# Earlier softplus and decay activations in the input projection, and later, split setup waits in the scan stage

A Trainium2 kernel in raw Bass, reviewed for correctness before it was run.

## The reference

~~~python
import numpy as np
import jax
import jax.numpy as jnp
def _softmax(x, axis=-1):
    return jax.nn.softmax(x, axis=axis)
def _gelu(x):
    return jax.nn.gelu(x, approximate=True)
def _silu(x):
    return jax.nn.silu(x)
def _sigmoid(x):
    return jax.nn.sigmoid(x)
def _layernorm(x, axis=-1, eps=1e-05):
    m = jnp.mean(x, axis=axis, keepdims=True)
    v = jnp.var(x, axis=axis, keepdims=True)
    return (x - m) / jnp.sqrt(v + eps)
def _scatter_add(tgt, idx, src, axis=0):
    return tgt.at[idx].add(src)
def _segment_sum(src, seg, n):
    return jax.ops.segment_sum(src, seg, n)
kernel_name = 'mk_macaron_d1_jaxref_r8_ff24c4'
def setup_inputs(seed: int=0):
    np.random.seed(seed)
    _w = jnp.asarray
    def _L0_attn_setup():
        import jax, jax.numpy as jnp
        import numpy as np
        from jax import lax
        BATCH = 2
        SEQ = 256
        HID = 256
        EXPAND = 2
        INTER = EXPAND * HID
        HEADS = 64
        PDIM = INTER // HEADS
        NSTATE = 128
        G = 1
        HPG = HEADS // G
        KCONV = 4
        GTS = G * NSTATE
        CONV_DIM = INTER + 2 * GTS
        PROJ_DIM = 2 * INTER + 2 * GTS + HEADS
        EPS = 1e-05
        MUP = (0.25, 0.5, 0.5, 0.5, 1.0)
        def _mup_vector():
            return jnp.concatenate([jnp.full((INTER,), MUP[0], jnp.float32), jnp.full((INTER,), MUP[1], jnp.float32), jnp.full((GTS,), MUP[2], jnp.float32), jnp.full((GTS,), MUP[3], jnp.float32), jnp.full((HEADS,), MUP[4], jnp.float32)])
        def _forward(hidden_states, in_proj_w, conv_w, conv_b, A_log, D, dt_bias, norm_w, out_proj_w):
            b, l, _ = hidden_states.shape
            proj = hidden_states @ in_proj_w * _mup_vector()
            z = proj[..., :INTER]
            xBC = proj[..., INTER:INTER + CONV_DIM]
            dt = proj[..., INTER + CONV_DIM:]
            xBC_cl = jnp.swapaxes(xBC, 1, 2)
            conv = lax.conv_general_dilated(xBC_cl, conv_w[:, None, :], window_strides=(1,), padding=((KCONV - 1, 0),), feature_group_count=CONV_DIM)
            xBC = jax.nn.silu(jnp.swapaxes(conv + conv_b[None, :, None], 1, 2))
            x = xBC[..., :INTER].reshape(b, l, G, HPG, PDIM)
            Bm = xBC[..., INTER:INTER + GTS].reshape(b, l, G, NSTATE)
            Cm = xBC[..., INTER + GTS:].reshape(b, l, G, NSTATE)
            dt = jax.nn.softplus(dt + dt_bias)
            A = -jnp.exp(A_log)
            dA = jnp.exp(dt * A).reshape(b, l, G, HPG)
            dtx = dt.reshape(b, l, G, HPG)[..., None] * x
            def step(state, inp):
                dA_t, dtx_t, B_t, C_t = inp
                state = state * dA_t[..., None, None] + jnp.einsum('bgcp,bgn->bgcpn', dtx_t, B_t)
                y_t = jnp.einsum('bgn,bgcpn->bgcp', C_t, state)
                return (state, y_t)
            inputs = (jnp.moveaxis(dA, 1, 0), jnp.moveaxis(dtx, 1, 0), jnp.moveaxis(Bm, 1, 0), jnp.moveaxis(Cm, 1, 0))
            state0 = jnp.zeros((b, G, HPG, PDIM, NSTATE), hidden_states.dtype)
            _, ys = lax.scan(step, state0, inputs)
            y = jnp.moveaxis(ys, 0, 1) + D.reshape(1, 1, G, HPG, 1) * x
            y = y.reshape(b, l, INTER)
            yg = y.reshape(b, l, G, INTER // G)
            var = jnp.mean(jnp.square(yg), axis=-1, keepdims=True)
            yn = (yg * lax.rsqrt(var + EPS)).reshape(b, l, INTER) * norm_w
            out = yn * jax.nn.silu(z)
            return out @ out_proj_w
        key = jax.random.key(seed)
        ks = jax.random.split(key, 8)
        hidden_states = jax.random.normal(ks[0], (BATCH, SEQ, HID), jnp.float32)
        in_proj_w = jax.random.normal(ks[1], (HID, PROJ_DIM), jnp.float32) * 0.02
        conv_w = jax.random.normal(ks[2], (CONV_DIM, KCONV), jnp.float32) * 0.2
        conv_b = jnp.zeros((CONV_DIM,), jnp.float32)
        A_log = jnp.log(jnp.arange(1, HEADS + 1, dtype=jnp.float32))
        D = jnp.ones((HEADS,), jnp.float32)
        dt_bias = jax.random.uniform(ks[3], (HEADS,), jnp.float32)
        norm_w = jnp.ones((INTER,), jnp.float32)
        out_proj_w = jax.random.normal(ks[4], (INTER, HID), jnp.float32) * 0.02
        return dict(hidden_states=hidden_states, in_proj_w=in_proj_w, conv_w=conv_w, conv_b=conv_b, A_log=A_log, D=D, dt_bias=dt_bias, norm_w=norm_w, out_proj_w=out_proj_w)
    _L0_attn_in = _L0_attn_setup()
    def _L0_ffn_setup():
        import jax, jax.numpy as jnp
        import numpy as np
        HIDDEN = 256
        INTER = 688
        LUT_SIZE = 16
        def _ghost_linear(x, idx, lut):
            w = lut[idx]
            return jnp.einsum('bsh,oh->bso', x, w)
        key = jax.random.key(seed)
        k_x, k_lut, k_g, k_u, k_d = jax.random.split(key, 5)
        x = jax.random.normal(k_x, (2, 512, HIDDEN), dtype=jnp.float32)
        lut = jax.random.normal(k_lut, (LUT_SIZE,), dtype=jnp.float32) * 0.02
        gate_idx = jax.random.randint(k_g, (INTER, HIDDEN), 0, LUT_SIZE, dtype=jnp.int32)
        up_idx = jax.random.randint(k_u, (INTER, HIDDEN), 0, LUT_SIZE, dtype=jnp.int32)
        down_idx = jax.random.randint(k_d, (HIDDEN, INTER), 0, LUT_SIZE, dtype=jnp.int32)
        return {'x': x, 'lut': lut, 'gate_idx': gate_idx, 'up_idx': up_idx, 'down_idx': down_idx}
    _L0_ffn_in = _L0_ffn_setup()
    _d = {'L0_attn_hidden_states': _L0_attn_in['hidden_states'], 'L0_attn_in_proj_w': _L0_attn_in['in_proj_w'], 'L0_attn_conv_w': _L0_attn_in['conv_w'], 'L0_attn_conv_b': _L0_attn_in['conv_b'], 'L0_attn_A_log': _L0_attn_in['A_log'], 'L0_attn_D': _L0_attn_in['D'], 'L0_attn_dt_bias': _L0_attn_in['dt_bias'], 'L0_attn_norm_w': _L0_attn_in['norm_w'], 'L0_attn_out_proj_w': _L0_attn_in['out_proj_w'], 'L0_ffn_lut': _L0_ffn_in['lut'], 'L0_ffn_gate_idx': _L0_ffn_in['gate_idx'], 'L0_ffn_up_idx': _L0_ffn_in['up_idx'], 'L0_ffn_down_idx': _L0_ffn_in['down_idx']}
    _x0 = _d['L0_attn_hidden_states']
    _d['L0_attn_hidden_states'] = jax.random.normal(jax.random.fold_in(jax.random.key(seed), 1), (1, 2048, 256), dtype=_x0.dtype)
    del _x0
    return _d
def reference(L0_attn_hidden_states, L0_attn_in_proj_w, L0_attn_conv_w, L0_attn_conv_b, L0_attn_A_log, L0_attn_D, L0_attn_dt_bias, L0_attn_norm_w, L0_attn_out_proj_w, L0_ffn_lut, L0_ffn_gate_idx, L0_ffn_up_idx, L0_ffn_down_idx):
    def _L0_attn_ref(hidden_states, in_proj_w, conv_w, conv_b, A_log, D, dt_bias, norm_w, out_proj_w):
        import jax, jax.numpy as jnp
        import numpy as np
        from jax import lax
        BATCH = 2
        SEQ = 256
        HID = 256
        EXPAND = 2
        INTER = EXPAND * HID
        HEADS = 64
        PDIM = INTER // HEADS
        NSTATE = 128
        G = 1
        HPG = HEADS // G
        KCONV = 4
        GTS = G * NSTATE
        CONV_DIM = INTER + 2 * GTS
        PROJ_DIM = 2 * INTER + 2 * GTS + HEADS
        EPS = 1e-05
        MUP = (0.25, 0.5, 0.5, 0.5, 1.0)
        def _mup_vector():
            return jnp.concatenate([jnp.full((INTER,), MUP[0], jnp.float32), jnp.full((INTER,), MUP[1], jnp.float32), jnp.full((GTS,), MUP[2], jnp.float32), jnp.full((GTS,), MUP[3], jnp.float32), jnp.full((HEADS,), MUP[4], jnp.float32)])
        def _forward(hidden_states, in_proj_w, conv_w, conv_b, A_log, D, dt_bias, norm_w, out_proj_w):
            b, l, _ = hidden_states.shape
            proj = hidden_states @ in_proj_w * _mup_vector()
            z = proj[..., :INTER]
            xBC = proj[..., INTER:INTER + CONV_DIM]
            dt = proj[..., INTER + CONV_DIM:]
            xBC_cl = jnp.swapaxes(xBC, 1, 2)
            conv = lax.conv_general_dilated(xBC_cl, conv_w[:, None, :], window_strides=(1,), padding=((KCONV - 1, 0),), feature_group_count=CONV_DIM)
            xBC = jax.nn.silu(jnp.swapaxes(conv + conv_b[None, :, None], 1, 2))
            x = xBC[..., :INTER].reshape(b, l, G, HPG, PDIM)
            Bm = xBC[..., INTER:INTER + GTS].reshape(b, l, G, NSTATE)
            Cm = xBC[..., INTER + GTS:].reshape(b, l, G, NSTATE)
            dt = jax.nn.softplus(dt + dt_bias)
            A = -jnp.exp(A_log)
            dA = jnp.exp(dt * A).reshape(b, l, G, HPG)
            dtx = dt.reshape(b, l, G, HPG)[..., None] * x
            def step(state, inp):
                dA_t, dtx_t, B_t, C_t = inp
                state = state * dA_t[..., None, None] + jnp.einsum('bgcp,bgn->bgcpn', dtx_t, B_t)
                y_t = jnp.einsum('bgn,bgcpn->bgcp', C_t, state)
                return (state, y_t)
            inputs = (jnp.moveaxis(dA, 1, 0), jnp.moveaxis(dtx, 1, 0), jnp.moveaxis(Bm, 1, 0), jnp.moveaxis(Cm, 1, 0))
            state0 = jnp.zeros((b, G, HPG, PDIM, NSTATE), hidden_states.dtype)
            _, ys = lax.scan(step, state0, inputs)
            y = jnp.moveaxis(ys, 0, 1) + D.reshape(1, 1, G, HPG, 1) * x
            y = y.reshape(b, l, INTER)
            yg = y.reshape(b, l, G, INTER // G)
            var = jnp.mean(jnp.square(yg), axis=-1, keepdims=True)
            yn = (yg * lax.rsqrt(var + EPS)).reshape(b, l, INTER) * norm_w
            out = yn * jax.nn.silu(z)
            return out @ out_proj_w
        return _forward(hidden_states, in_proj_w, conv_w, conv_b, A_log, D, dt_bias, norm_w, out_proj_w)
    def _L0_ffn_ref(x, lut, gate_idx, up_idx, down_idx):
        import jax, jax.numpy as jnp
        import numpy as np
        HIDDEN = 256
        INTER = 688
        LUT_SIZE = 16
        def _ghost_linear(x, idx, lut):
            w = lut[idx]
            return jnp.einsum('bsh,oh->bso', x, w)
        gate = _ghost_linear(x, gate_idx, lut)
        up = _ghost_linear(x, up_idx, lut)
        h = jax.nn.silu(gate) * up
        return _ghost_linear(h, down_idx, lut)
    x = L0_attn_hidden_states
    x = x + 0.5 * _L0_ffn_ref(_layernorm(x, axis=-1), L0_ffn_lut, L0_ffn_gate_idx, L0_ffn_up_idx, L0_ffn_down_idx)
    x = x + _L0_attn_ref(_layernorm(x, axis=-1), L0_attn_in_proj_w, L0_attn_conv_w, L0_attn_conv_b, L0_attn_A_log, L0_attn_D, L0_attn_dt_bias, L0_attn_norm_w, L0_attn_out_proj_w)
    x = x + 0.5 * _L0_ffn_ref(_layernorm(x, axis=-1), L0_ffn_lut, L0_ffn_gate_idx, L0_ffn_up_idx, L0_ffn_down_idx)
    return x
_drawn_inputs = setup_inputs
def setup_inputs(seed=0):
    import zlib
    import numpy as np
    out = dict(_drawn_inputs(seed))
    spreads = {'L0_attn_conv_b': (0.0, 0.442), 'L0_attn_D': (1.0, 0.6), 'L0_attn_norm_w': (1.0, 0.6)}
    factors = {'L0_attn_in_proj_w': 3.021,
     'L0_attn_conv_w': 5.586,
     'L0_attn_A_log': 8.0,
     'L0_attn_dt_bias': 8.0,
     'L0_attn_out_proj_w': 3.012}
    for name, (base, spread) in spreads.items():
        noise = np.random.default_rng([zlib.crc32(name.encode()), seed]).standard_normal(out[name].shape)
        drawn = base * np.exp(spread * noise) if base else spread * noise
        out[name] = jnp.asarray(drawn.astype(out[name].dtype))
    for name, factor in factors.items():
        out[name] = (out[name] * factor).astype(out[name].dtype)
    return out
~~~

## The kernel before

This version passed the check below.

Parts that the change does not touch are left out, as marked.

~~~python
from contextlib import ExitStack
import concourse.bass as bass
from concourse import mybir
F32 = mybir.dt.float32
F32R = mybir.dt.float32r
I32 = mybir.dt.int32
ALU = mybir.AluOpType
ACT = mybir.ActivationFunctionType
P = 128
L = 2048
HID = 256
KC = HID // P
TILES = L // P
GT = 4
GROUPS = TILES // GT
GN = GT * P
FF = 688
FCH = 6
FLAST = FF - 5 * P
LUT = 16
INTER = 512
HEADS = 64
PD = INTER // HEADS
NS = 128
KCONV = 4
CONV = INTER + 2 * NS
PROJ = 2 * INTER + 2 * NS + HEADS
PCH = 11
XCH = CONV // P
Q = 32
NB = P // Q
BLOCKS = L // Q
HG = 16
EPS = 1e-5
MUP_Z, MUP_X = 0.25, 0.5
GUC = 11
# ... lines 37 to 40 left out
def build_weights(nc, T, A, norm):
    with ExitStack() as ctx:
        sb = lambda n, s, d=F32: ctx.enter_context(nc.sbuf_tensor(n, s, d))
        sem = lambda n: ctx.enter_context(nc.semaphore(n))
# ... lines 45 to 52 left out
        bank = [ctx.enter_context(nc.psum_tensor(f"look{b}", [P, 2, 2, P], F32)) for b in range(2)]
# ... lines 54 to 59 left out
        DOWN = [(m, 2 * P * j, min(2 * P, FF - 2 * P * j), [(f, min(P, FF - P * f)) for f in (2 * j, 2 * j + 1)])
# ... lines 61 to 116 left out
        def _(dve):
# ... lines 118 to 124 left out
            for k in range(LUT):
                for hl, part in enumerate((lut_h, lut_l)):
                    dve.tensor_scalar(diag[:, k, hl, :], T["ident"][:, :], part[:, k:k + 1].bitcast(F32), None,
                                      ALU.mult).then_inc(diag_ok, 1)
                dve.tensor_scalar(mask[0][:, k, :], gu_idx[:, 0, :], float(k), None, ALU.is_equal
                                  ).then_inc(mask_ok, 1)
            def masks(b, src, n, unit):
                dve.wait_ge(prod_ok, unit + 1)
                for k in range(LUT):
                    dve.tensor_scalar(mask[b][:, k, 0:n], src, float(k), None, ALU.is_equal).then_inc(mask_ok, 1)
            dve.sem_inc(prod_ok, 2)
            gu = gu_idx[:, :, :].rearrange("p c h -> p (c h)")
# ... lines 137 to 190 left out
        def _(pe):
            def lookup(b, unit):
                pe.wait_ge(evac_ok, unit + 1)
                for n in range(2):
                    for k in range(LUT):
                        if n == 0 and k % 4 == 0:
                            pe.wait_ge(mask_ok, unit * LUT + k + 4)
                            if isinstance(unit, int) and unit == 0:
                                pe.wait_ge(diag_ok, 2 * (k + 4))
                        ins = pe.matmul(bank[b][:, n, :, :], mask[b][:, k, P * n:P * n + P], diag[:, k, :, :],
# ... lines 201 to 210 left out
class Norm:
    def __init__(self, nc, ctx, T, tag, side="left"):
        sb = lambda n, s, d=F32: ctx.enter_context(nc.sbuf_tensor(tag + n, s, d, side=side))
        sem = lambda n: ctx.enter_context(nc.semaphore(tag + n))
# ... lines 215 to 222 left out
        self.pt = [ctx.enter_context(nc.psum_tensor(f"{tag}pt{k}", [P, GN], F32)) for k in range(KC)]
# ... lines 224 to 235 left out
    def dve_stats(self, dve, g):
# ... lines 237 to 242 left out
        dve.wait_ge(self.mv_ok, (g + self.base) * GT + GT)
        dve.tensor_scalar(self.ve[:, :], self.mv[:, :, 1], EPS, None, ALU.add).then_inc(self.ve_ok, 1)
    def pool_rstd(self, pool, g):
        pool.wait_ge(self.ve_ok, g + self.base + 1)
# ... lines 247 to 276 left out
def build_ffn(nc, T, tag, norm, out=None):
    with ExitStack() as ctx:
        sb = lambda n, s, d=F32: ctx.enter_context(nc.sbuf_tensor(tag + n, s, d))
        ps = lambda n, s: ctx.enter_context(nc.psum_tensor(tag + n, s, F32))
        sem = lambda n: ctx.enter_context(nc.semaphore(tag + n))
        first = out is None
        hT = sb("hT", [P, 2, FCH, GN], F32R)
        sg = [sb(f"sg{b}", [P, GN]) for b in range(2)]
# ... lines 285 to 292 left out
        PAIRS = GT // 2
# ... lines 294 to 297 left out
        def _(dve):
# ... lines 299 to 304 left out
            def body(g, ahead):
                for c in range(FCH):
# ... lines 307 to 315 left out
                    dve.tensor_tensor(hT[0:r, 1, c, :], h[0:r, :], hT[0:r, 0, c, :].bitcast(F32),
                                      ALU.subtract).then_inc(h_lo, 1)
                    if ahead and c == 0:
                        norm.dve_stats(dve, g + 1)
                    if ahead and c == 2:
                        norm.dve_xn(dve, g + 1)
                    dve.wait_ge(h_lo, g * FCH + c + 1)
# ... lines 323 to 356 left out
        def _(pe):
# ... lines 358 to 362 left out
            def body(g, ahead):
# ... lines 364 to 377 left out
                LASTC = (FCH - 1,)
# ... lines 379 to 393 left out
        def _(sp):
            if out is None:
                for name in ("wgu", "wd"):
                    chip = T[name][tuple([slice(None)] * len(T[name].shape))].bitcast(F32)
                    sp.dma_start(T[name + "_dram"], chip).then_inc(stored, 16)
                sp.wait_ge(stored, 32)
# ... lines 400 to 405 left out
def build_in_proj(nc, T, norm):
    with ExitStack() as ctx:
        sb = lambda n, s, d=F32: ctx.enter_context(nc.sbuf_tensor(n, s, d))
        sem = lambda n: ctx.enter_context(nc.semaphore(n))
        norm.base = GROUPS
        HALO = KCONV - 1
# ... lines 412 to 414 left out
        bank = [ctx.enter_context(nc.psum_tensor(f"pj{b}", [P, GN], F32)) for b in range(4)]
# ... lines 416 to 419 left out
        H = GN // 2
        HB = H // Q
        HT = H // P
# ... lines 423 to 426 left out
        pt_dt = ctx.enter_context(nc.psum_tensor("pt_dt", [P, HT, P], F32))
        pt_cp = ctx.enter_context(nc.psum_tensor("pt_cp", [P, HT + 1, P], F32))
# ... lines 429 to 436 left out
        ORDER = (10, 8, 9, 4, 5, 6, 7, 0, 1, 2, 3)
        V_CH, P_CH = (0, 1, 2, 3), (4, 5)
        EV_FREE = 3
        block = ctx.enter_context(nc.Block())
        def evacuated(g, place):
            return g * PCH + (place + 1 + EV_FREE)
        @block.vector
        def _(dve):
            dve.tensor_scalar(cw[:, :, :], cw[:, :, :], MUP_X, None, ALU.mult).then_inc(w_ok, 1)
            dve.memset(pre[:, 0:len(V_CH), 0:HALO], 0.0).then_inc(carry_v, len(V_CH))
            dve.wait_ge(w_ok, 1)
# ... lines 448 to 450 left out
            dve.wait_ge(eA_ok, 1)
            dve.tensor_scalar(A[:, :], eA[:, :], -1.0, None, ALU.mult).then_inc(A_ok, 1)
            dve.wait_ge(zero_ok, 1)
            def one_plus_e(g):
                dve.wait_ge(exp_ok, g + 1)
                dve.tensor_scalar(u[:, :], e[:, :], 1.0, None, ALU.add).then_inc(u_ok, 1)
                dve.wait_ge(u_ok, g + 1)
                dve.scalar_tensor_tensor(e[:, :], u[:, :], 1.0, e[:, :], ALU.subtract, ALU.subtract
# ... lines 459 to 490 left out
            def body(g, ahead):
# ... lines 492 to 498 left out
                for c in V_CH:
# ... lines 500 to 509 left out
                    if c == 1:
                        products(g)
                    if ahead and c == 2:
                        norm.dve_lo(dve, g + 1)
                by_token(g)
            over_groups(dve, body)
        @block.gpsimd
        def _(pool):
# ... lines 518 to 523 left out
            def body(g, ahead):
                if ahead:
                    norm.pool_rstd(pool, g + 1)
                n = m = 0
                for j, c in enumerate(P_CH):
                    dst = cv[:, c, bass.ds(g * GN, GN)]
                    after(first_ok, g * len(P_CH) + j + 1)
                    pool.tensor_tensor(dst, dst, first[:, j, :], ALU.add).then_inc(tap_p, 1)
                    n += 1
                    for k in range(HALO - 1):
                        after(tap_p, g * (HALO * len(P_CH)) + n)
                        pool.tensor_scalar(prod[:, :], pre[:, c, k:k + GN], cw[:, c, k:k + 1], None,
                                           ALU.mult).then_inc(prod_ok, 1)
                        m += 1
                        after(prod_ok, g * ((HALO - 1) * len(P_CH)) + m)
                        pool.tensor_tensor(dst, dst, prod[:, :], ALU.add).then_inc(tap_p, 1)
                        n += 1
                    after(tap_p, g * (HALO * len(P_CH)) + n)
                    pool.tensor_copy(pre[:, c, 0:HALO], pre[:, c, GN:GN + HALO]).then_inc(carry_p, 1)
            over_groups(pool, body)
        @block.scalar
        def _(act):
            act.sem_inc(ev_ok, EV_FREE)
            act.sem_inc(a_ok, 1)
            act.sem_inc(dttok_ok, 1)
            act.activation(eA[:, :], T["a_log"][:, :], ACT.Exp).then_inc(eA_ok, 1)
            act.wait_ge(w_ok, 1)
            act.wait_ge(A_ok, 1)
            def body(g, ahead):
                for place, c in enumerate(ORDER):
                    act.wait_ge(mm_ok, g * PCH + place + 1)
                    src = bank[place % 4][:, :]
                    if c < 4:
                        act.activation(zs[:, c, bass.ds(g * GN, GN)], src, ACT.Silu, scale=MUP_Z).then_inc(ev_ok, 1)
                    elif c < 4 + XCH:
                        x = c - 4
                        if x in V_CH:
                            act.wait_ge(carry_v, g * len(V_CH) + V_CH.index(x) + 1)
                        else:
                            act.wait_ge(carry_p, g * len(P_CH) + P_CH.index(x) + 1)
                        act.activation(pre[:, x, HALO:HALO + GN], src, ACT.Copy).then_inc(pre_ok, 1)
                        act.activation(cv[:, x, bass.ds(g * GN, GN)], src, ACT.Identity, scale=cw[:, x, HALO:HALO + 1],
                                       bias=cb[:, x:x + 1]).then_inc(ev_ok, 1)
                        if x in P_CH:
                            act.wait_ge(pre_ok, g * XCH + P_CH.index(x) + 1)
                            act.activation(first[:, P_CH.index(x), :], pre[:, x, HALO - 1:HALO - 1 + GN], ACT.Copy,
                                           scale=cw[:, x, HALO - 1:HALO]).then_inc(first_ok, 1)
                    else:
                        act.wait_ge(dt_ok, done(g - 1))
                        for k, r in halves:
                            ins = act.activation(raw[r, :], bank[place % 4][r, H * k:H * k + H], ACT.Identity,
                                                 bias=T["dt_b"][r, 0:1])
                            ins.then_inc(raw_ok, 1)
                        act.wait_ge(raw_ok, g * 2 + 2)
                        act.sem_inc(ev_ok, 1)
                        act.activation(e[:, :], raw[:, :], ACT.Abs).then_inc(abs_ok, 1)
                        act.wait_ge(abs_ok, g + 1)
                        act.activation(e[:, :], e[:, :], ACT.Exp, scale=-1.0).then_inc(exp_ok, 1)
                    if place == 2:
                        act.wait_ge(u_ok, g + 1)
                        act.activation(ln[:, :], u[:, :], ACT.Ln).then_inc(ln_ok, 1)
                    if place == 4:
                        act.wait_ge(dt_ok, done(g))
                        act.wait_ge(a_sent, g * 32 + 32)
                        act.wait_ge(cp_ok, done(g - 1))
                        act.activation(a[:, :], dt[:, :], ACT.Exp, scale=A[:, 0:1]).then_inc(a_ok, 1)
                    if ahead and place == 6:
                        norm.act_hi(act, g + 1)
                    if place == 8:
                        act.wait_ge(tr_dt, done(g))
                        cols = T["dt_tok"][:, :, :].rearrange("p t h -> p (t h)")[:, bass.ds(g * (GT * HEADS),
                                                                                            GT * HEADS)]
                        act.activation(cols.rearrange("p (k t h) -> p k t h", k=2, h=HEADS),
                                       pt_dt[:, :, :].rearrange("p t (k h) -> p k t h", k=2), ACT.Copy
                                       ).then_inc(dttok_ok, 1)
            over_groups(act, body)
        @block.tensor
        def _(pe):
            x_hi, x_lo = norm.xT[:, 0], norm.xT[:, 1]
            pe.sem_inc(tr_dt, 1)
            pe.sem_inc(tr_cp, 1)
            def body(g, ahead):
                for place, c in enumerate(ORDER):
                    last_user = place - 4 if place >= 4 else PCH - 4 + (place + 1) % 4 - PCH
                    pe.wait_ge(ev_ok, g * PCH + max(last_user + 1 + EV_FREE, 1))
                    for kc in range(KC):
                        if place == 0:
                            norm.pe_ready(pe, g, kc)
                        last = split_mm(pe, bank[place % 4][:, :], win[:, 0, kc, c, :], win[:, 1, kc, c, :],
                                        x_hi[:, kc, norm.tokens(g)], x_lo[:, kc, norm.tokens(g)], kc == 0, kc == KC - 1)
                    last.then_inc(mm_ok, 1)
                    if ahead and place == 4:
                        norm.pe_transpose(pe, g + 1)
                    if place == 7:
                        pe.wait_ge(dt_ok, done(g))
                        pe.wait_ge(dttok_ok, done(g - 1))
                        for t in range(HT):
                            last = pe.transpose(pt_dt[:, t, :], dt[:, P * t:P * t + P], T["ident"][:, :])
                        last.then_inc(tr_dt, 1)
                    if place == PCH - 1:
                        pe.wait_ge(dend_ok, g + 1)
                        pe.wait_ge(cpg_ok, done(g - 1))
                        for t in range(HT):
                            pe.transpose(pt_cp[:, t, :], cp[:, P * t:P * t + P], T["ident"][:, :])
                        pe.transpose(pt_cp[0:HB, HT, :], dend[:, :], T["ident"][:, :]).then_inc(tr_cp, 1)
            over_groups(pe, body)
        @block.sync
        def _(sp):
            sp.sem_inc(a_sent, 32)
            sp.sem_inc(dend_sent, 16)
            with sp.Fori(0, GROUPS) as g:
                sp.wait_ge(az_ok, g + 1)
                for k, r in halves:
                    sp.dma_start(T["a_dram"].rearrange("b h i -> h b i")[:, bass.ds(g * (2 * HB) + HB * k, HB), :],
                                 a[r, :].rearrange("h (b i) -> h b i", i=Q)).then_inc(a_sent, 16)
                sp.wait_ge(dendT_ok, g + 1)
                sp.dma_start(T["dend_dram"][bass.ds(g * (2 * HB), 2 * HB), :].rearrange("(k b) h -> b k h", k=2),
                             dendT[:, :].rearrange("b (k h) -> b k h", k=2)).then_inc(dend_sent, 16)
            sp.wait_ge(a_sent, 32 + 32 * GROUPS)
            sp.wait_ge(dend_sent, 16 + 16 * GROUPS)
def build_scan(nc, T):
    with ExitStack() as ctx:
        sb = lambda n, s, d=F32: ctx.enter_context(nc.sbuf_tensor(n, s, d))
        ps = lambda n, s: ctx.enter_context(nc.psum_tensor(n, s, F32))
        sem = lambda n: ctx.enter_context(nc.semaphore(n))
        HI = HEADS * Q
# ... lines 650 to 653 left out
        mmat = sb("mmat", [P, HEADS, Q])
        xbd = sb("xbd", [P, HEADS, NB, PD])
        xT = [sb(f"xs_{b}", [P, 4, P]) for b in range(4)]
        bc = [sb(f"bc_{b}", [P, 2, P]) for b in range(4)]
# ... lines 658 to 666 left out
        X, BG = ps("X", [P, INTER]), ps("BG", [P, NS + Q + 1])
# ... lines 668 to 670 left out
        names = ("scan_ok", "smul_ok", "xs_ok", "bc_ok", "tr_ok", "gs_ok", "bm_ok", "xdt_ok", "xbd_ok", "xr_ok",
                 "m_ok", "new_ok", "add_ok", "yint_ok", "intra_ok", "yi_ok", "y_ok", "ytr_ok", "yf_ok", "sq_ok",
                 "u_ok", "uhi_ok", "ulo_ok", "red_ok", "ss_ok", "ve_ok", "rs_ok", "out_ok", "res_ok", "set_ok",
                 "eye_ok")
        s = {n: sem("c_" + n) for n in names}
        d0_in = [sem(f"d0_in{b}") for b in range(2)]
        dend_in = [sem(f"dend_in{b}") for b in range(2)]
        loaded = sem("ffn_loaded")
        FREE = dict(scan_ok=2, smul_ok=8, m_ok=2, yint_ok=2, new_ok=4, intra_ok=1, xdt_ok=1, bm_ok=4, gs_ok=1,
                    add_ok=2, y_ok=1, yf_ok=16, res_ok=1, xbd_ok=4, ytr_ok=1, sq_ok=1, uhi_ok=1, ss_ok=1,
                    out_ok=1, u_ok=1, ulo_ok=1, red_ok=1, ve_ok=2)
        PER = dict(smul_ok=4, new_ok=4, bm_ok=4, add_ok=4, xbd_ok=4, yf_ok=4)
        cv, zs, x_res, wout = T["cv"], T["zs"], T["x_res"], T["wout"]
        block = ctx.enter_context(nc.Block())
        def times(tile, mul):
            i, c = tile
            return c * mul if i is None else i * (4 * mul) + c * mul
        def count(name, tile, after=0, part=0):
            i, c = tile
            per = PER.get(name, 1)
            base = FREE.get(name, 0) + (part if part else per)
            return times((i, c + after), per) + base
        def wait(eng, name, tile, after=0, part=0):
            value = count(name, tile, after, part)
            if tile[0] is not None or value > 0:
                eng.wait_ge(s[name], value)
        def half(tile):
            i, c = tile
            return c // 2 + 1 if i is None else i * 2 + c // 2 + 1
        def pipeline(eng, step):
            for t in range(2):
                step(t, None, True, t >= 1, False)
            with eng.Fori(0, (TILES - 4) // 4) as i:
                for k in range(4):
                    step(2 + k, i, True, True, True)
            for t in range(TILES - 2, TILES + 2):
                step(t, None, t < TILES, t - 1 < TILES, True)
        @block.sync
        def _(sp):
            with sp.Fori(0, TILES // 4) as i:
                for c in range(4):
                    tile = (i, c)
                    wait(sp, "scan_ok", tile, -2)
                    for b in range(NB):
                        src = T["a_dram"].rearrange("b h i -> b (h i)")[bass.ds(i * 16 + c * 4 + b, 1), :]
                        sp.dma_start(d0[c % 2][Q * b:Q * b + Q, :], src.broadcast_to([Q, HI])).then_inc(d0_in[c % 2], 16)
                    wait(sp, "smul_ok", tile, -2)
                    src = T["dend_dram"].rearrange("(t b) h -> t (b h)", b=NB)[bass.ds(i * 4 + c, 1), :]
                    sp.dma_start(dend[c % 2][:, :, :].rearrange("p b h -> p (b h)"),
                                 src.broadcast_to([P, NB * HEADS])).then_inc(dend_in[c % 2], 16)
            wait(sp, "xs_ok", (None, TILES - 1))
            wait(sp, "bc_ok", (None, TILES - 1))
            for name in ("wgu", "wd"):
                chip = T[name][tuple([slice(None)] * len(T[name].shape))].bitcast(F32)
                sp.dma_start(chip, T[name + "_dram"]).then_inc(loaded, 16)
            sp.wait_ge(loaded, 32)
        @block.scalar
        def _(act):
            act.sem_inc(s["bm_ok"], FREE["bm_ok"])
            act.sem_inc(s["gs_ok"], FREE["gs_ok"])
            act.sem_inc(s["xbd_ok"], FREE["xbd_ok"])
            act.sem_inc(s["sq_ok"], FREE["sq_ok"])
            act.sem_inc(s["uhi_ok"], FREE["uhi_ok"])
            act.wait_ge(s["set_ok"], 3)
            def silus(n):
                tok = bass.ds(times(n, P), P)
                wait(act, "yf_ok", n, -4)
                act.activation(xT[n[1] % 4][:, :, :], cv[:, 0:4, tok], ACT.Silu).then_inc(s["xs_ok"], 1)
                wait(act, "yint_ok", n, -4)
                act.activation(bc[n[1] % 4][:, :, :], cv[:, 4:6, tok], ACT.Silu).then_inc(s["bc_ok"], 1)
            def step(c, i, do_a, do_b, do_c):
                a, z = (i, c), (i, c - 2)
                if do_a:
                    wait(act, "tr_ok", a)
                    wait(act, "m_ok", a, -2)
                    act.activation(gs[c % 2][:, :], BG[:, NS:NS + Q], ACT.Copy).then_inc(s["gs_ok"], 1)
                    wait(act, "new_ok", a, -2)
                    for b in range(NB):
                        r = slice(Q * b, Q * b + Q)
                        act.activation(bm[c % 2][r, b, :], BG[r, 0:NS], ACT.Copy).then_inc(s["bm_ok"], 1)
                if do_c:
                    wait(act, "yf_ok", z)
                    wait(act, "red_ok", z, -1)
                    act.activation(sq[:, :], yf[:, :], ACT.Square).then_inc(s["sq_ok"], 1)
                    wait(act, "u_ok", z)
                    wait(act, "out_ok", z, -1)
                    act.activation(uh[:, 0, :, :], u[:, :].rearrange("p (g t) -> p g t", g=4), ACT.Copy
                                   ).then_inc(s["uhi_ok"], 1)
                if do_a:
                    if i is not None or c < TILES - 1:
                        silus((i, c + 1))
                    wait(act, "xdt_ok", a)
                    wait(act, "intra_ok", a, -1)
                    for b in range(NB):
                        r = slice(Q * b, Q * b + Q)
                        act.activation(xbd[r, :, b, :], xdt[r, :].rearrange("p (h d) -> p h d", d=PD), ACT.Copy
                                       ).then_inc(s["xbd_ok"], 1)
            silus((None, 0))
            pipeline(act, step)
        @block.vector
        def _(dve):
            for n in ("scan_ok", "xdt_ok", "y_ok", "yf_ok", "res_ok", "u_ok", "ulo_ok", "red_ok", "ve_ok"):
                dve.sem_inc(s[n], FREE[n])
            dve.memset(s0[0][:, :], 0.0).then_inc(s["add_ok"], FREE["add_ok"])
            dve.wait_ge(s["eye_ok"], 2)
            def add(b_, c, b):
                wait(dve, "new_ok", b_, 0, b + 1)
                wait(dve, "smul_ok", b_, 0, b + 1)
                dst = s123[:, b, :] if b < NB - 1 else s0[c % 2][:, :]
                dve.tensor_tensor(dst, tmp[:, :], new[b % 2][:, :], ALU.add).then_inc(s["add_ok"], 1)
            def decay_scan(c, pieces):
                lflat = lmat[:, :, :].rearrange("p h i -> p (h i)")
                for q in pieces:
                    cols = slice(HG * Q * q, HG * Q * (q + 1))
                    ins = dve.tensor_tensor_scan(lflat[:, cols], d0[c % 2][:, cols], eye_q[:, :], 0.0,
                                                 ALU.mult, ALU.add)
                return ins
            def step(c, i, do_a, do_b, do_c):
                a, b_, z = (i, c), (i, c - 1), (i, c - 2)
                if do_a:
                    wait(dve, "tr_ok", a)
                    wait(dve, "xbd_ok", a, -1)
                    wait(dve, "xr_ok", a, -1)
                    dt = T["dt_tok"][:, :, :].rearrange("p t h -> p (t h)")[:, bass.ds(times(a, HEADS), HEADS)]
                    dve.tensor_tensor(xdt[:, :].rearrange("p (h d) -> p h d", d=PD),
                                      X[:, :].rearrange("p (h d) -> p h d", d=PD),
                                      dt.unsqueeze(2).broadcast_to([P, HEADS, PD]), ALU.mult).then_inc(s["xdt_ok"], 1)
                if do_c:
                    wait(dve, "ytr_ok", z)
                    wait(dve, "sq_ok", z, -1)
                    wait(dve, "u_ok", z, -1)
                    for g in range(4):
                        dve.scalar_tensor_tensor(
                            yf[:, P * g:P * g + P].rearrange("p (b t) -> p b t", b=NB),
                            xT[(c - 2) % 4][:, g, :].rearrange("p (b t) -> p b t", b=NB), T["d_ch"][:, g:g + 1],
                            ytr[:, :, Q * g:Q * g + Q], ALU.mult, ALU.add).then_inc(s["yf_ok"], 1)
                    wait(dve, "yf_ok", z)
                    wait(dve, "uhi_ok", z, -1)
                    wait(dve, "ulo_ok", z, -1)
                    dve.tensor_tensor(u[:, :].rearrange("p (g t) -> p g t", g=4),
                                      yf[:, :].rearrange("p (g t) -> p g t", g=4),
                                      zs[:, :, bass.ds(times(z, P), P)], ALU.mult).then_inc(s["u_ok"], 1)
                if do_b:
                    wait(dve, "yint_ok", b_, -1)
                    add(b_, c, 0)
                if do_c:
                    wait(dve, "sq_ok", z)
                    wait(dve, "ss_ok", z, -1)
                    dve.tensor_reduce(ssum[:, :], sq[:, :].rearrange("p (g t) -> p t g", g=4),
                                      mybir.AxisListType.X, ALU.add).then_inc(s["red_ok"], 1)
                    wait(dve, "uhi_ok", z)
                    dve.tensor_tensor(uh[:, 1, :, :].rearrange("p g t -> p (g t)"), u[:, :],
                                      uh[:, 0, :, :].bitcast(F32).rearrange("p g t -> p (g t)"), ALU.subtract
                                      ).then_inc(s["ulo_ok"], 1)
                if do_b:
                    add(b_, c, 1)
                if do_a:
                    dve.wait_ge(d0_in[c % 2], half(a) * (16 * NB))
                    wait(dve, "m_ok", a, -1)
                    decay_scan(c, (0, 1))
                if do_b:
                    add(b_, c, 2)
                if do_c:
                    wait(dve, "ss_ok", z)
                    dve.tensor_scalar(ve[:, :], BG[:, NS + Q:NS + Q + 1], 1.0 / INTER, EPS, ALU.mult, ALU.add
                                      ).then_inc(s["ve_ok"], 1)
                if do_a:
                    decay_scan(c, (2, 3)).then_inc(s["scan_ok"], 1)
                if do_b:
                    add(b_, c, 3)
                if do_a:
                    wait(dve, "xdt_ok", a)
                    wait(dve, "scan_ok", a)
                    wait(dve, "new_ok", a, -1)
                    dve.tensor_tensor(xr[:, :].rearrange("p (h d) -> p h d", d=PD),
                                      xdt[:, :].rearrange("p (h d) -> p h d", d=PD),
                                      lmat[:, :, Q - 1:Q].broadcast_to([P, HEADS, PD]), ALU.mult
                                      ).then_inc(s["xr_ok"], 1)
                if do_b:
                    wait(dve, "yint_ok", b_)
                    wait(dve, "ytr_ok", b_, -1)
                    cp = T["cp_g"][:, :, :, :].rearrange("p t b h -> p (t b h)")[:, bass.ds(times(b_, HEADS), HEADS)]
                    dve.tensor_tensor(y[:, :].rearrange("p (h d) -> p h d", d=PD),
                                      yint[:, :, :].rearrange("p b (h d) -> p (b h) d", d=PD),
                                      cp.unsqueeze(2).broadcast_to([P, HEADS, PD]), ALU.mult).then_inc(s["yi_ok"], 1)
                    wait(dve, "yi_ok", b_)
                    wait(dve, "intra_ok", b_)
                    dve.tensor_tensor(y[:, :], y[:, :], intra[:, :, :, :].rearrange("p b h d -> p (b h d)"),
                                      ALU.add).then_inc(s["y_ok"], 1)
                if do_c:
                    wait(dve, "out_ok", z)
                    wait(dve, "rs_ok", z)
                    xt = x_res[:, :, :].rearrange("p t c -> p (t c)")[:, bass.ds(times(z, HID), HID)]
                    dve.scalar_tensor_tensor(xt, outp[:, :], rstd[:, 0:1], xt, ALU.mult, ALU.add
                                             ).then_inc(s["res_ok"], 1)
            pipeline(dve, step)
        @block.gpsimd
        def _(pool):
            pool.sem_inc(s["smul_ok"], FREE["smul_ok"])
            pool.sem_inc(s["m_ok"], FREE["m_ok"])
            pool.memset(xbd[:, :, :, :], 0.0).then_inc(s["set_ok"], 1)
            for b in range(2):
                pool.memset(bm[b][:, :, :], 0.0).then_inc(s["set_ok"], 1)
            pool.memset(eye_q[:, :], 0.0).then_inc(s["eye_ok"], 1)
            pool.wait_ge(s["eye_ok"], 1)
            for b in range(NB):
                part = eye_q[Q * b:Q * b + Q, :].rearrange("p (h i) -> p h i", i=Q)
                ins = pool.affine_select(out=part, in_=part, compare_op=ALU.not_equal, fill=1.0, base=0,
                                         pattern=[[0, HG], [-1, Q]], channel_multiplier=1)
            ins.then_inc(s["eye_ok"], 1)
            def step(c, i, do_a, do_b, do_c):
                a, b_, z = (i, c), (i, c - 1), (i, c - 2)
                if do_b:
                    pool.wait_ge(dend_in[(c - 1) % 2], half(b_) * 16)
                    for b in range(NB):
                        wait(pool, "add_ok", b_, 0, b) if b else wait(pool, "add_ok", b_, -1)
                        src = s0[(c - 1) % 2][:, :] if b == 0 else s123[:, b - 1, :]
                        pool.tensor_tensor(tmp[:, :].rearrange("p (h d) -> p h d", d=PD),
                                           src.rearrange("p (h d) -> p h d", d=PD),
                                           dend[(c - 1) % 2][:, b, :].unsqueeze(2).broadcast_to([P, HEADS, PD]),
                                           ALU.mult).then_inc(s["smul_ok"], 1)
                if do_c:
                    wait(pool, "ve_ok", z)
                    wait(pool, "res_ok", z, -1)
                    pool.tensor_tensor(rstd[:, :], ve[:, :], T["m_half"][:, 0:1], ALU.pow).then_inc(s["rs_ok"], 1)
                if do_a:
                    wait(pool, "scan_ok", a)
                    wait(pool, "gs_ok", a)
                    wait(pool, "intra_ok", a, -1)
                    pool.tensor_tensor(mmat[:, :, :], lmat[:, :, :],
                                       gs[c % 2][:, :].unsqueeze(1).broadcast_to([P, HEADS, Q]), ALU.mult
                                       ).then_inc(s["m_ok"], 1)
            pipeline(pool, step)
        @block.tensor
        def _(pe):
            for n in ("yint_ok", "new_ok", "intra_ok", "ytr_ok", "ss_ok", "out_ok"):
                pe.sem_inc(s[n], FREE[n])
            def new_state(b_, c, b):
                pe.wait_ge(s["add_ok"], times(b_, NB) + b + 1)
                pe.matmul(new[b % 2][:, :], bm[(c - 1) % 2][:, b, :], xr[:, :], start=True, stop=True
                          ).then_inc(s["new_ok"], 1)
            def intra_heads(heads):
                for hh in heads:
                    for g in range(4):
                        h = HG * g + hh
                        ins = pe.matmul(intra[Q * g:Q * g + Q, :, hh, :], mmat[:, h, :], xbd[:, h, :, :],
                                        start=True, stop=True)
                return ins
            def step(c, i, do_a, do_b, do_c):
                a, b_, z = (i, c), (i, c - 1), (i, c - 2)
                if do_a:
                    wait(pe, "xs_ok", a)
                    wait(pe, "xdt_ok", a, -1)
                    for g in range(4):
                        pe.transpose(X[:, P * g:P * g + P], xT[c % 4][:, g, :], T["ident"][:, :])
                    wait(pe, "bc_ok", a)
                    wait(pe, "bm_ok", a, -1)
                    wait(pe, "gs_ok", a, -1)
                    wait(pe, "ve_ok", a, -3)
                    pe.transpose(BG[:, 0:NS], bc[c % 4][:, 0, :], T["ident"][:, :])
                    for b in range(NB):
# ... lines 932 to 975 left out
def build(nc, A, out):
    T = {}
    for name, shape, dt in (("a_dram", (BLOCKS, HEADS, Q), F32), ("dend_dram", (BLOCKS, HEADS), F32),
                            ("wgu_dram", (P, 2, KC, GUC, P), F32), ("wd_dram", (P, 2, FCH, HID), F32)):
        T[name] = nc.dram_tensor(name, shape, dt, kind="Internal").ap()
    with ExitStack() as base:
        def put(stack, *tensors, side="left"):
            for name, shape, *dt in tensors:
                T[name] = stack.enter_context(nc.sbuf_tensor(f"{name}_{len(T)}", shape, (dt or [F32])[0], side=side))
# ... lines 985 to 1001 left out
        with ExitStack() as ffn2:
            for name, shape, dt in ffn_w:
                ffn2.enter_context(nc.sbuf_tensor(name + "_again", shape, dt))
            build_ffn(nc, T, "f2_", Norm(nc, ffn2, T, "n2_"), out)
_INS = dict(x="L0_attn_hidden_states", in_w="L0_attn_in_proj_w", conv_w="L0_attn_conv_w", conv_b="L0_attn_conv_b",
# ... lines 1007 to 1009 left out
def kernel(**inputs):
# ... lines 1011 to 1015 left out
    for short, name in _INS.items():
        a = _np.ascontiguousarray(inputs[name])
        arrays[f"in_{short}"] = a
        args[short] = nc.dram_tensor(f"in_{short}", a.shape, mybir.dt.from_np(a.dtype), kind="ExternalInput").ap()
    out = nc.dram_tensor("out_0", (1, L, HID), F32, kind="ExternalOutput").ap()
# ... lines 1021 to 1023 left out
~~~

## The change

The change shortens two waits. In the input projection the scalar engine takes the logarithm directly after the exponential of the dt chunk, and forms the decay `a` two places earlier, so that the vector engine gets its dt inputs sooner. In the scan stage the start-up waits on the zeroed `bm` and `xbd` tiles and on `eye_q` move to their first use. The GpSimd memsets are reordered so that the tiles needed first are cleared first.

~~~diff
--- before.py
+++ after.py
@@ -578,12 +578,11 @@
                         act.sem_inc(ev_ok, 1)
                         act.activation(e[:, :], raw[:, :], ACT.Abs).then_inc(abs_ok, 1)
                         act.wait_ge(abs_ok, g + 1)
                         act.activation(e[:, :], e[:, :], ACT.Exp, scale=-1.0).then_inc(exp_ok, 1)
-                    if place == 2:
                         act.wait_ge(u_ok, g + 1)
                         act.activation(ln[:, :], u[:, :], ACT.Ln).then_inc(ln_ok, 1)
-                    if place == 4:
+                    if place == 2:
                         act.wait_ge(dt_ok, done(g))
                         act.wait_ge(a_sent, g * 32 + 32)
                         act.wait_ge(cp_ok, done(g - 1))
                         act.activation(a[:, :], dt[:, :], ACT.Exp, scale=A[:, 0:1]).then_inc(a_ok, 1)
@@ -730,9 +729,8 @@
             act.sem_inc(s["gs_ok"], FREE["gs_ok"])
             act.sem_inc(s["xbd_ok"], FREE["xbd_ok"])
             act.sem_inc(s["sq_ok"], FREE["sq_ok"])
             act.sem_inc(s["uhi_ok"], FREE["uhi_ok"])
-            act.wait_ge(s["set_ok"], 3)
             def silus(n):
                 tok = bass.ds(times(n, P), P)
                 wait(act, "yf_ok", n, -4)
                 act.activation(xT[n[1] % 4][:, :, :], cv[:, 0:4, tok], ACT.Silu).then_inc(s["xs_ok"], 1)
@@ -744,8 +742,10 @@
                     wait(act, "tr_ok", a)
                     wait(act, "m_ok", a, -2)
                     act.activation(gs[c % 2][:, :], BG[:, NS:NS + Q], ACT.Copy).then_inc(s["gs_ok"], 1)
                     wait(act, "new_ok", a, -2)
+                    if i is None and c == 0:
+                        act.wait_ge(s["set_ok"], 2)
                     for b in range(NB):
                         r = slice(Q * b, Q * b + Q)
                         act.activation(bm[c % 2][r, b, :], BG[r, 0:NS], ACT.Copy).then_inc(s["bm_ok"], 1)
                 if do_c:
@@ -760,8 +760,10 @@
                     if i is not None or c < TILES - 1:
                         silus((i, c + 1))
                     wait(act, "xdt_ok", a)
                     wait(act, "intra_ok", a, -1)
+                    if i is None and c == 0:
+                        act.wait_ge(s["set_ok"], 3)
                     for b in range(NB):
                         r = slice(Q * b, Q * b + Q)
                         act.activation(xbd[r, :, b, :], xdt[r, :].rearrange("p (h d) -> p h d", d=PD), ACT.Copy
                                        ).then_inc(s["xbd_ok"], 1)
@@ -771,9 +773,8 @@
         def _(dve):
             for n in ("scan_ok", "xdt_ok", "y_ok", "yf_ok", "res_ok", "u_ok", "ulo_ok", "red_ok", "ve_ok"):
                 dve.sem_inc(s[n], FREE[n])
             dve.memset(s0[0][:, :], 0.0).then_inc(s["add_ok"], FREE["add_ok"])
-            dve.wait_ge(s["eye_ok"], 2)
             def add(b_, c, b):
                 wait(dve, "new_ok", b_, 0, b + 1)
                 wait(dve, "smul_ok", b_, 0, b + 1)
                 dst = s123[:, b, :] if b < NB - 1 else s0[c % 2][:, :]
@@ -825,8 +826,10 @@
                 if do_b:
                     add(b_, c, 1)
                 if do_a:
                     dve.wait_ge(d0_in[c % 2], half(a) * (16 * NB))
+                    if i is None and c == 0:
+                        dve.wait_ge(s["eye_ok"], 2)
                     wait(dve, "m_ok", a, -1)
                     decay_scan(c, (0, 1))
                 if do_b:
                     add(b_, c, 2)
@@ -867,12 +870,12 @@
         @block.gpsimd
         def _(pool):
             pool.sem_inc(s["smul_ok"], FREE["smul_ok"])
             pool.sem_inc(s["m_ok"], FREE["m_ok"])
-            pool.memset(xbd[:, :, :, :], 0.0).then_inc(s["set_ok"], 1)
             for b in range(2):
                 pool.memset(bm[b][:, :, :], 0.0).then_inc(s["set_ok"], 1)
             pool.memset(eye_q[:, :], 0.0).then_inc(s["eye_ok"], 1)
+            pool.memset(xbd[:, :, :, :], 0.0).then_inc(s["set_ok"], 1)
             pool.wait_ge(s["eye_ok"], 1)
             for b in range(NB):
                 part = eye_q[Q * b:Q * b + Q, :].rearrange("p (h i) -> p h i", i=Q)
                 ins = pool.affine_select(out=part, in_=part, compare_op=ALU.not_equal, fill=1.0, base=0,
~~~

## The check

The check is the build for the chip, then a run in the instruction-level simulator with its race detector on. The run must end, and the outputs must be finite and agree with the reference within bounds. The ways it can end:

A. it passes
B. a data race: two accesses to the same memory (SBUF, PSUM or DRAM) that nothing orders, a PSUM bank conflict among them
C. a semaphore race: a wait that different increments can meet, or an increment or clear that is not ordered with a wait and can change what the wait sees
D. deadlock or hang: instructions wait on each other for ever, whether the build finds the cycle, the simulator stops, or the run times out
E. NaN or inf turns up in an output or on the way
F. wrong values: finite, but they differ from the reference by more than the check allows
G. a read of memory that was never written or still holds another tile's data, or an access out of bounds
H. the build refuses the kernel: no space, an operand or instruction that the hardware rules do not allow, or a check of the builder such as low-precision accumulation
I. the chip stops the program with an error

## The review, before the run

**Order of waits in the input projection (least trusted).** ScalarE now blocks at place 0 on `act.wait_ge(u_ok, g + 1)` and at place 2 on `act.wait_ge(dt_ok, done(g))`. With `ORDER = (10, 8, 9, 4, 5, ...)`, places 0 to 2 are dt and the two `P_CH` chunks. The first `V_CH` chunk is evacuated at place 3.

- For `u_ok`: the old code already needed it before place 3, so `one_plus_e(g)` cannot sit behind a `V_CH` evacuation of the same group. It waits only on `exp_ok`, which is raised just before. Work left over from g-1, such as `by_token`, needs PE, earlier ScalarE places and SP's transfers of earlier groups.
- For `dt_ok`: the old code needed it after place 4, with chunks x=0 and x=1 already evacuated. If the vector body computed dt after its c=0 taps, ScalarE would now stop before place 3 while VectorE waits for place 3, a deadlock. Those vector lines are not shown.
- The visible shape argues against that. `products(g)` runs at c == 1 and consumes `a`. Seven lines precede the `V_CH` loop, room for `one_plus_e`, the dt step and the norm calls. Moving Ln earlier pays off most if VectorE waits for it there. This stays the main doubt.

**WAR on `ln`, `u`, `e`, `raw`.** Place 0 begins with `act.wait_ge(dt_ok, done(g - 1))`, so the previous group's dt is finished before `raw`, `e` and now `ln` are overwritten. Ln(g) reads `u` after `u_ok` reaches g+1. VectorE's in-place rewrite of `e` follows `exp_ok`, and Ln does not touch `e`.

**WAR on `a`.** The three waits move together with the activation. `a_sent` starts at 32 and gains 32 per group, so `g * 32 + 32` means that every earlier group's transfers have landed. `cp_ok` at `done(g - 1)` comes from `products(g-1)`. SP issues those transfers before its `dendT_ok` wait of the same group, so nothing loops back to ScalarE in group g.

**Counts.** `ln_ok`, `a_ok`, `exp_ok` and `ev_ok` get the same number of increments per group, so PE's bank-reuse arithmetic is unchanged. Pool's `P_CH` work still receives `first_ok` at places 1 and 2; the place 2 increment precedes the new wait.

**`set_ok`.** Pool now increments it for `bm[0]`, `bm[1]`, then `xbd`: 1, 2, 3. ScalarE waits for 2 before its first `bm` copy and for 3 before its first `xbd` copy. All increments come from one engine in program order, so 2 means both `bm` tiles. Pool's set-up depends only on its own `eye_ok`, so no cycle forms. PE reads the zeroed parts behind ScalarE's increments: `xbd_ok` for tile 0 needs 4 + 4 = 8, and the second four follow the wait. `bm[1]` at tile 1 is covered by the same wait for 2.

**`eye_ok`.** The only visible reader of `eye_q` outside Pool is `decay_scan`. The wait for 2 stands before `decay_scan(c, (0, 1))`, and pieces (2, 3) follow on the same engine. Pool still waits for `eye_ok` 1 before `affine_select`.

**The guard.** `if i is None and c == 0` is true only on the first step. The loop steps carry a non-None `i`, and the tail steps have c = 14 to 17. The first step has `do_a` set, so each guard is reached. `silus((None, 0))` and the first `gs` copy now run before any `set_ok` wait, but touch neither `bm` nor `xbd`.

**Numerics, space, shapes.** No expression, tile or operand changes. Ln and Exp stay on ScalarE with the same inputs, so values should be identical.

Chances: A 79%, B 5%, C 2%, D 10%, E 1%, F 1%, G 1%, H 0.5%, I 0.5%.

Forecast: A.

## The result

The version failed with a data race.

~~~text
RaceCondition: Serialization hazard (Pool instruction with Q7 core 2 writing SBUF partitions 32-47 then Pool instruction with Q7 core 0 writing SBUF partitions 32-47): the earlier instruction is Pool instruction #79 and engine Pool is only synchronized with Pool instructions through #78 when the current instruction issues; two Q7 cores both reading, or both writing, the same 16 SBUF partitions at the same time can corrupt data and hang the Pool engine (seen on trn2 hardware). Make the Pool engine wait for the earlier instruction's completion before it issues the current one.
Earlier instruction:
I-3895 :  PL Memset out=[dt.float32@xbd_set:[[2048, 128], [1, 2048]]] mode=Const constant=0  update:S[c_set_ok]++1
Current instruction:
I-3900 :  PL TensorScalarAffineSelect out=[dt.float32@eye_q_set+16384:[[512, 32], [1, 512]]] in=[R[Pool_val_1065353216_3901], dt.float32@eye_q_set+16384:[[512, 32], [1, 512]]] base=0 pattern=[[0, 16], [-1, 32]] channel_multiplier=1 compare_op=AluOpType.not_equal fill_value=nan 
~~~

## The repair

A later version passed the same check. Against the failing version:

~~~diff
--- before.py
+++ after.py
@@ -870,18 +870,19 @@
         @block.gpsimd
         def _(pool):
             pool.sem_inc(s["smul_ok"], FREE["smul_ok"])
             pool.sem_inc(s["m_ok"], FREE["m_ok"])
             for b in range(2):
                 pool.memset(bm[b][:, :, :], 0.0).then_inc(s["set_ok"], 1)
             pool.memset(eye_q[:, :], 0.0).then_inc(s["eye_ok"], 1)
             pool.memset(xbd[:, :, :, :], 0.0).then_inc(s["set_ok"], 1)
             pool.wait_ge(s["eye_ok"], 1)
+            pool.wait_ge(s["set_ok"], 3)
             for b in range(NB):
                 part = eye_q[Q * b:Q * b + Q, :].rearrange("p (h i) -> p h i", i=Q)
                 ins = pool.affine_select(out=part, in_=part, compare_op=ALU.not_equal, fill=1.0, base=0,
                                          pattern=[[0, HG], [-1, Q]], channel_multiplier=1)
             ins.then_inc(s["eye_ok"], 1)
             def step(c, i, do_a, do_b, do_c):
                 a, b_, z = (i, c), (i, c - 1), (i, c - 2)
                 if do_b:
                     pool.wait_ge(dend_in[(c - 1) % 2], half(b_) * 16)
~~~

## Why

The fault lies in moving one memset on the GpSimd engine behind the memset whose semaphore the next wait uses. Before the change the set-up order was `xbd`, `bm[0]`, `bm[1]`, `eye_q`, and then `pool.wait_ge(s["eye_ok"], 1)`. That semaphore is raised by the last of the four memsets, so the one wait covered the whole set-up.

After the change the order is `bm[0]`, `bm[1]`, `eye_q`, `xbd`, and then the same wait. The semaphore is now raised by the memset just in front of the `xbd` memset. The wait can pass while `pool.memset(xbd[:, :, :, :], 0.0)` is still running, and the `affine_select` loop follows with nothing else in between.

The message fits this count. The earlier instruction, #79, is the memset of `xbd_set`. Pool is synchronized through #78, and the instruction just before the `xbd` memset in the code is the `eye_q` memset that raises `eye_ok`.

The current instruction has output `eye_q_set+16384:[[512, 32], [1, 512]]`. With rows of 512 elements, 16384 / 512 = 32, so it starts at partition 32 and covers partitions 32 to 63. With `Q = 32` that is trip `b = 1` of the `affine_select` loop.

The two instructions share no bytes; one writes `xbd` and the other `eye_q`. They share a group of 16 partitions, served by different Q7 cores. By the message, core 2 writes partitions 32-47 for the 128-partition memset, and core 0 writes the same partitions for the `affine_select`. This fits a core numbering that starts at each instruction's first partition. Under that reading trip `b = 0` puts cores 0 and 1 on partitions 0 to 31, as the memset does, which explains why `b = 1` is reported first. Trips 2 and 3 would meet the memset in the same way, but the run stopped before showing it.

The repair adds one line, `pool.wait_ge(s["set_ok"], 3)`, before the loop. `set_ok` gets one increment from each `bm` memset and the last from `xbd`, all on Pool, so 3 is reached only when the `xbd` memset has completed. This is a real completion wait of the kind that the message asks for, so it removes the overlap and does not merely silence the check. The older `eye_ok` wait stays; whether it could now go was not run.

With the repair `eye_q` is finished only after the whole of `xbd` is cleared. The failing version already had the `affine_select` loop behind the `xbd` memset in Pool's program order, so the reordering brought only the memset of `eye_q` forward, not its finished pattern. Putting `xbd` back in front of the `eye_q` memset should also cure it, since the older order passed; with the rest of this change that was not run.

The other edits have nothing to do with the fault. The earlier Ln and `a` activations, the split `set_ok` waits on ScalarE and the moved `eye_ok` wait on VectorE all stay in the version that passed.

The evidence does not settle how Q7 cores are assigned to an instruction that starts above partition 0, beyond this one message.

## On a chip

It can go wrong there, by the tool message, which says that two Q7 cores writing the same 16 partitions at once "can corrupt data and hang the Pool engine (seen on trn2 hardware)"; no chip run of this kernel is shown. The Trainium skill's page "GPSIMD Engine Reference" supports the premise that consecutive Pool instructions are no barrier between the Q7 cores, but the harm it measures is a stale read, not this pair of writes to different tensors.

## The review in hindsight

The review missed the fault, giving B 5% and its largest doubt to a deadlock over `dt_ok` that the repaired run rules out.

The step that went wrong is "Pool still waits for `eye_ok` 1 before `affine_select`." The review checked that the wait was still there, not what it still covered. In the old order the semaphore came from the last memset. In the new order one memset stands between the increment and the wait.

A second step, "All increments come from one engine in program order, so 2 means both `bm` tiles", was sound for the counts on ScalarE. No matching question was asked about Pool against itself. For memory hazards the review looked at instructions that touch the same tile, and `xbd` and `eye_q` are different tiles.

The code shows the exposed pair: a memset over all 128 partitions, then instructions over `eye_q[Q * b:Q * b + Q, :]`, with no wait on the first. The skill's GpSimd page says that consecutive Pool instructions do not hold the eight cores together, a reason to look at that pair. That two different cores serve one partition group here, and that their writes to different tensors count, is shown only by the tool message.

## What to carry to other kernels

When instructions on one engine are reordered around a wait, list again what that wait covers: an instruction moved behind the one that raises the semaphore is no longer covered. On GpSimd, program order does not order the Q7 cores against each other.
